# A change to a kernel

A Trainium2 kernel in raw Bass. Each change is traced through the code before it is run; then its result is given, and at the end why.

## The inputs

From the reference program:

~~~python
kernel_name = 'mk_rec_standalone_d1_rec_r8_f6c60e'
_drawn_inputs = setup_inputs
def setup_inputs(seed: int=0):
    np.random.seed(seed)
    _w = jnp.asarray
    def _rec_inputs():
        import jax
        import jax.numpy as jnp
        _rk = jax.random.key(seed)
        r_x = -0.000520686 + 1.00062 * jax.random.normal(jax.random.fold_in(_rk, 1), (512, 32, 32), jnp.float32)
        return r_x
    r_x = _rec_inputs()
    def _L0_rec_setup():
        import jax, jax.numpy as jnp
        import numpy as np
        def _cin(x, Ws, bs):
            B, F, D = x.shape
            h = x
            directs = []
            n_layers = len(Ws)
            for i, (W, b) in enumerate(zip(Ws, bs)):
                O = W.shape[0]
                H = h.shape[1]
                z = jnp.einsum('bhd,bmd,ohm->bod', h, x, W.reshape(O, H, F))
                z = jax.nn.relu(z + b[None, :, None])
                if i < n_layers - 1:
                    half = O // 2
                    h, direct = (z[:, :half, :], z[:, half:, :])
                else:
                    direct = z
                directs.append(direct)
            out = jnp.concatenate(directs, axis=1)
            return jnp.sum(out, axis=-1)
        key = jax.random.key(seed)
        ks = jax.random.split(key, 4)
        B, F, D = (256, 32, 32)
        x = jax.random.normal(ks[0], (B, F, D), dtype=jnp.float32)
        W0 = jax.random.normal(ks[1], (128, 32 * F), dtype=jnp.float32) * 0.05
        W1 = jax.random.normal(ks[2], (128, 64 * F), dtype=jnp.float32) * 0.05
        W2 = jax.random.normal(ks[3], (1, 64 * F), dtype=jnp.float32) * 0.05
        return {'x': x, 'W0': W0, 'b0': jnp.zeros((128,), jnp.float32), 'W1': W1, 'b1': jnp.zeros((128,), jnp.float32), 'W2': W2, 'b2': jnp.zeros((1,), jnp.float32)}
    _L0_rec_all = _L0_rec_setup()
    _L0_rec_in = {k: v for k, v in _L0_rec_all.items() if k in ('W0', 'b0', 'W1', 'b1', 'W2', 'b2')}
    del _L0_rec_all
    return {'r_x': r_x, 'L0_rec_W0': _L0_rec_in['W0'], 'L0_rec_b0': _L0_rec_in['b0'], 'L0_rec_W1': _L0_rec_in['W1'], 'L0_rec_b1': _L0_rec_in['b1'], 'L0_rec_W2': _L0_rec_in['W2'], 'L0_rec_b2': _L0_rec_in['b2']}
def setup_inputs(seed=0):
    import zlib
    import numpy as np
    out = dict(_drawn_inputs(seed))
    spreads = {'L0_rec_b0': (0.0, 0.1), 'L0_rec_b1': (0.0, 0.1)}
    factors = {}
    for name, (base, spread) in spreads.items():
        noise = np.random.default_rng([zlib.crc32(name.encode()), seed]).standard_normal(out[name].shape)
        drawn = base * np.exp(spread * noise) if base else spread * noise
        out[name] = jnp.asarray(drawn.astype(out[name].dtype))
    for name, factor in factors.items():
        out[name] = (out[name] * factor).astype(out[name].dtype)
    return out
~~~

## The kernel

This version passes the check below.

~~~python
from contextlib import ExitStack
import concourse.bass as bass
from concourse import mybir
F32 = mybir.dt.float32
F32R = mybir.dt.float32r
BF16 = mybir.dt.bfloat16
ALU = mybir.AluOpType
ACT = mybir.ActivationFunctionType
AX_X = mybir.AxisListType.X
P = 128
FIELDS = 32
D = 32
CHUNK = 512
PAIR = 2 * CHUNK
HALF = 64
T0 = 5
T1 = 16
SLOTS = T0 + T1
SYM_ROWS = 16 * FIELDS + FIELDS // 2
PARTS = 3
RING = 7
AHEAD = 4
GROUP = 4
LO_ON_VECTOR = (1, 4, 7, 9, 14, 16, 19)
LO_LAG = 2
B_PAIR = PAIR // D
LAYER2_TILE = 5
BLOCKS = PAIR // P
Q = PAIR // 4
STACKED = T0 - 1
PARTS_AT = {T0 + 5 * g + 2 * step: (step, g + 1) for g in range(3) for step in range(PARTS)}
CUTS = {T0 + 5 * g + 2 * step + 1: (step, g + 1) for g in range(3) for step in range(PARTS - 1)}
def count_lo(k, on_vector, first=0):
    return sum((s in LO_ON_VECTOR) == on_vector for s in range(first, k + 1))
class Slot:
    def __init__(self, i, k, last=False):
        first = T0 if last else 0
        self.k, self.i = k, i
        self.layer1 = k >= T0
        self.pair = i if self.layer1 else i + 1
        self.tile = k - T0 if self.layer1 else k
        self.before = T0 + SLOTS * i + (k - first)
        self.done = self.before + 1
        self.ring = (T0 + (SLOTS * i if last else 0) + k - first) % RING
        if self.layer1 and self.tile < 2:
            self.spread_free = None if isinstance(i, int) and i == 0 else self.before - 1 - (T0 - first)
        else:
            self.spread_free = self.before - 1
        self.on_vector = k in LO_ON_VECTOR
        self.stacked = k == STACKED
        self.lo = (count_lo(T0 - 1, self.on_vector) + count_lo(SLOTS - 1, self.on_vector) * i
                   + count_lo(k, self.on_vector, first))
class FirstSlot(Slot):
    def __init__(self, k):
        self.k, self.layer1, self.pair, self.tile = k, False, 0, k
        self.before, self.done = k, k + 1
        self.ring = k % RING
        self.on_vector = k in LO_ON_VECTOR
        self.stacked = k == STACKED
        self.lo = count_lo(k, self.on_vector)
def cin_kernel(nc, x, x_wrapped, x_cols, w0_straight, w0_mirrored, b0, w1, b1, w2, b2, sel, ident, pick_b, out):
    n_cols = x.shape[1]
    pairs = n_cols // PAIR
    last = pairs - 1
    q_cols = n_cols // 4
    group_cols = GROUP * Q
    samples = n_cols // D
    with ExitStack() as ctx:
        def sb(name, shape, dt=F32):
            return ctx.enter_context(nc.sbuf_tensor(name, shape, dt))
        def psum(name, shape):
            return ctx.enter_context(nc.psum_tensor(name, shape, F32))
        def sem(name):
            return ctx.enter_context(nc.semaphore(name))
        w0a = sb("w0a", [P, T0, P])
        w0b = sb("w0b", [P, T0, P])
        w1s = sb("w1s", [P, T1, P])
        w0_hi = sb("w0_hi", [P, T0, P], F32R)
        w0_lo = sb("w0_lo", [P, STACKED, P], F32R)
        w1_hi = sb("w1_hi", [P, T1, P], F32R)
        w1_lo = sb("w1_lo", [P, T1, P], F32R)
        w2s = sb("w2s", [HALF, FIELDS])
        b0s = sb("b0s", [P, 1])
        b1s = sb("b1s", [P, 1])
        b2s = sb("b2s", [P, 1])
        sels = sb("sels", [PARTS * FIELDS, T1, P], BF16)
        idents = sb("idents", [P, P])
        pick_bs = sb("pick_bs", [P, 4])
        xq = sb("xq", [P, 2, group_cols])
        xq_parts = sb("xq_parts", [P, PARTS, group_cols], BF16)
        xp = sb("xp", [PARTS * FIELDS, PAIR], BF16)
        x4 = sb("x4", [P, PAIR])
        x_shifted = sb("x_shifted", [P, T0, PAIR])
        xt = sb("xt", [P, n_cols // P * FIELDS])
        prod = sb("prod", [P, RING, PAIR])
        hi = sb("hi", [P, RING, PAIR], F32R)
        lo = sb("lo", [P, RING, PAIR], F32R)
        h1 = sb("h1", [P, PAIR])
        h2 = sb("h2", [HALF, PAIR])
        direct = sb("direct", [P, PAIR])
        sums = sb("sums", [P, samples + B_PAIR])
        v = sb("v", [P, BLOCKS * FIELDS])
        z2_in = sb("z2_in", [P, BLOCKS * pairs])
        z2 = sb("z2", [P, BLOCKS * pairs])
        res = sb("res", [P, 4, P + 1])
        xe = psum("xe", [P, 2, 2, CHUNK])
        acc0 = psum("acc0", [P, 2, CHUNK])
        acc1 = psum("acc1", [P, 2, CHUNK])
        parts_dram = nc.dram_tensor("parts_scratch", (P, PARTS, q_cols), BF16, kind="Internal").ap()
        x_shifted_zeroed = sem("x_shifted_zeroed")
        w0_loaded = sem("w0_loaded")
        w1_loaded = sem("w1_loaded")
        small_loaded = sem("small_loaded")
        final_loaded = sem("final_loaded")
        w0_summed = sem("w0_summed")
        w_hi_ready = sem("w_hi_ready")
        w_lo_ready = sem("w_lo_ready")
        xq_loaded = [sem(f"xq_loaded{place}") for place in range(2)]
        part_ready = sem("part_ready")
        rest_ready = sem("rest_ready")
        parts_stored = sem("parts_stored")
        xp_loaded = sem("xp_loaded")
        layer0_loaded = sem("layer0_loaded")
        xt_loaded = sem("xt_loaded")
        xe_ready = sem("xe_ready")
        prod_ready = sem("prod_ready")
        hi_ready = sem("hi_ready")
        lo_vector_ready = sem("lo_vector_ready")
        lo_pool_ready = sem("lo_pool_ready")
        slot_done = sem("slot_done")
        h1_ready = sem("h1_ready")
        direct0_ready = sem("direct0_ready")
        direct1_ready = sem("direct1_ready")
        h2_ready = sem("h2_ready")
        direct_summed = sem("direct_summed")
        u_ready = sem("u_ready")
        v_ready = sem("v_ready")
        z2_summed = sem("z2_summed")
        z2_ready = sem("z2_ready")
        turned = sem("turned")
        z2_final = sem("z2_final")
        res_ready = sem("res_ready")
        stored = sem("stored")
        block = ctx.enter_context(nc.Block())
        x_q = x.rearrange("m (q j i) -> j m q i", j=4, i=Q)
        parts_q = parts_dram.rearrange("(j m) r n -> r m j n", j=4)
        n_groups = pairs // GROUP
        layer0_dmas = 4 + 4 + 3
        @block.sync
        def _(sp):
            def load_xq(g):
                if g >= 2:
                    sp.wait_ge(part_ready, PARTS * (g - 1))
                for j in range(4):
                    sp.dma_start(xq[j * FIELDS:(j + 1) * FIELDS, g % 2, :].rearrange("p (q i) -> p q i", i=Q),
                                 x_q[j][:, g * GROUP:(g + 1) * GROUP, :]).then_inc(xq_loaded[g % 2], 16)
            def load_parts(q):
                for r in range(PARTS):
                    sp.dma_start(xp[r * FIELDS:(r + 1) * FIELDS, :].rearrange("p (j i) -> p j i", i=Q),
                                 parts_q[r][:, :, bass.ds(q * Q, Q)]).then_inc(xp_loaded, 16)
            def load_layer0(q):
                cols = bass.ds(q * PAIR, PAIR)
                for j in range(4):
                    rows = slice(j * FIELDS, (j + 1) * FIELDS)
                    sp.dma_start(x4[rows, :], x[:, cols]).then_inc(layer0_loaded, 16)
                    for_tiles = bass.AP(x_wrapped.tensor, j * n_cols, [[n_cols, FIELDS], [4 * n_cols, STACKED], [1, n_cols]])
                    sp.dma_start(x_shifted[rows, 0:STACKED, :], for_tiles[:, :, cols]).then_inc(layer0_loaded, 16)
                    if j < 3:
                        rest = slice(j * FIELDS, j * FIELDS + FIELDS // 2)
                        sp.dma_start(x_shifted[rest, STACKED, :], x[FIELDS // 2:, cols]).then_inc(layer0_loaded, 16)
            sp.wait_ge(x_shifted_zeroed, 1)
            load_layer0(0)
            sp.dma_start(w0a[:, :, :], w0_straight).then_inc(w0_loaded, 16)
            sp.dma_start(w0b[:, :, :], w0_mirrored).then_inc(w0_loaded, 16)
            load_xq(0)
            sp.dma_start(w1s[:, :, :], w1).then_inc(w1_loaded, 16)
            sp.dma_start(b0s[:, :], b0).then_inc(small_loaded, 16)
            sp.dma_start(b1s[:, :], b1).then_inc(small_loaded, 16)
            sp.dma_start(w2s[:, :], w2.rearrange("a (h m) -> (a h) m", m=FIELDS)).then_inc(small_loaded, 16)
            sp.dma_start(b2s[:, :], b2).then_inc(small_loaded, 16)
            sp.dma_start(sels[:, :, :], sel).then_inc(small_loaded, 16)
            sp.wait_ge(parts_stored, 16)
            load_parts(0)
            sp.wait_ge(prod_ready, T0)
            load_layer0(1)
            load_xq(1)
            load_xq(2)
            sp.dma_start(xt[:, :], x_cols).then_inc(xt_loaded, 16)
            sp.dma_start(idents[:, :], ident).then_inc(final_loaded, 16)
            sp.dma_start(pick_bs[:, :], pick_b).then_inc(final_loaded, 16)
            load_xq(3)
            def refill(q):
                sp.wait_ge(prod_ready, T0 + SLOTS * (q - 2) + T0)
                load_layer0(q)
                sp.wait_ge(xe_ready, T1 * (q - 1))
                load_parts(q - 1)
            refill(2)
            sp.wait_ge(parts_stored, 16 * n_groups)
            with sp.Fori(3, pairs) as q:
                refill(q)
            sp.wait_ge(xe_ready, T1 * last)
            load_parts(last)
            sp.wait_ge(res_ready, 9)
            sp.dma_start(out.rearrange("(q r) c -> q r c", r=4), res[:, :, :]).then_inc(stored, 16)
            sp.wait_ge(stored, 16)
        @block.tensor
        def _(pe):
            def spread(slot):
                if slot.tile == 0:
                    pe.wait_ge(xp_loaded, 16 * PARTS * (slot.pair + 1))
                if slot.spread_free is not None:
                    pe.wait_ge(prod_ready, slot.spread_free)
                for c in range(2):
                    mm = pe.matmul(xe[:, slot.tile % 2, c, :], sels[:, slot.tile, :], xp[:, c * CHUNK:(c + 1) * CHUNK],
                                   start=True, stop=True)
                mm.then_inc(xe_ready, 1)
            def contract(slot, c):
                acc = acc1 if slot.layer1 else acc0
                w_hi, w_lo, tiles = (w1_hi, w1_lo, T1) if slot.layer1 else (w0_hi, w0_lo, T0)
                cols = slice(c * CHUNK, (c + 1) * CHUNK)
                if c == 0:
                    pe.wait_ge(hi_ready, slot.done)
                    if slot.stacked:
                        pe.wait_ge(lo_vector_ready if slot.on_vector else lo_pool_ready, slot.lo)
                first, final = slot.tile == 0, slot.tile == tiles - 1
                if slot.stacked:
                    mm = pe.matmul(acc[:, c, :], w_hi[:, slot.tile, :], hi[:, slot.ring, cols], start=False, stop=True)
                    if c == 1:
                        mm.then_inc(slot_done, 1)
                    return
                pe.matmul(acc[:, c, :], w_hi[:, slot.tile, :], hi[:, slot.ring, cols], start=first, stop=False)
                pe.matmul(acc[:, c, :], w_lo[:, slot.tile, :], hi[:, slot.ring, cols], start=False, stop=False)
                if c == 0:
                    pe.wait_ge(lo_vector_ready if slot.on_vector else lo_pool_ready, slot.lo)
                mm = pe.matmul(acc[:, c, :], w_hi[:, slot.tile, :], lo[:, slot.ring, cols], start=False, stop=final)
                if c == 1:
                    mm.then_inc(slot_done, 1)
            def layer2(i, place, free):
                pe.wait_ge(prod_ready, free)
                pe.wait_ge(h2_ready, i + 1)
                for a in range(BLOCKS):
                    mm = pe.matmul(xe[:, place, 0, a * FIELDS:(a + 1) * FIELDS], h2[:, a * P:(a + 1) * P], w2s[:, :],
                                   start=True, stop=True)
                mm.then_inc(u_ready, 1)
            def body(i, is_first=False, is_last=False, before_last=False):
                first_k = T0 if is_last else 0
                slots = [Slot(i, k, is_last) for k in range(first_k, SLOTS)]
                after = [] if is_last else [Slot(i + 1, k, before_last) for k in range(T0 if before_last else 0, SLOTS)]
                ahead = slots[AHEAD:] + after[:AHEAD]
                for n, slot in enumerate(slots):
                    if slot.k == 0:
                        pe.wait_ge(h1_ready, 2 * (i + 1))
                        pe.wait_ge(direct0_ready, i + 1)
                    if slot.k == T0 and not is_first:
                        pe.wait_ge(direct1_ready, i)
                        pe.wait_ge(h2_ready, i)
                    if n < len(ahead) and ahead[n].layer1:
                        if slot.layer1 and slot.tile == LAYER2_TILE + 1 and not is_first:
                            pe.wait_ge(v_ready, i)
                        spread(ahead[n])
                    for c in range(2):
                        contract(slot, c)
                    if slot.layer1 and slot.tile == LAYER2_TILE and not is_first:
                        layer2(i - 1, (slot.tile + 1 + AHEAD) % 2, slot.done + AHEAD - 1)
            pe.wait_ge(w_hi_ready, 1)
            pe.wait_ge(w_lo_ready, 2)
            opening = [FirstSlot(k) for k in range(T0)]
            for slot in opening:
                for c in range(2):
                    contract(slot, c)
            pe.wait_ge(w_hi_ready, 2)
            pe.wait_ge(w_lo_ready, 3)
            pe.wait_ge(small_loaded, 16 * 5)
            body(0, is_first=True)
            with pe.Fori(1, last - 1) as i:
                body(i)
            body(last - 1, before_last=True)
            body(last, is_last=True)
            layer2(last, 0, T0 + SLOTS * last + T1)
            pe.wait_ge(final_loaded, 32)
            pe.wait_ge(direct_summed, pairs + 1)
            for r in range(4):
                if r >= 2:
                    pe.wait_ge(res_ready, 2 * (r - 1))
                for half in range(2):
                    rows = slice(half * HALF, (half + 1) * HALF)
                    start = half * B_PAIR + r
                    mm = pe.transpose((acc0, acc1)[half][:, r % 2, 0:HALF],
                                      sums[rows, start:start + samples - 3:4], idents[rows, rows])
                mm.then_inc(turned, 1)
            pe.wait_ge(z2_ready, 1)
            pe.matmul(xe[:, 1, 0, 0:4], z2[:, :], pick_bs[:, :], start=True, stop=True).then_inc(z2_final, 1)
        @block.vector
        def _(dve):
            dve.memset(x_shifted[:, STACKED, :], 0.0).then_inc(x_shifted_zeroed, 1)
            def cut(step, g):
                dve.wait_ge(part_ready, PARTS * g + step + 1)
                dve.tensor_tensor(xq[:, g % 2, :], xq[:, g % 2, :], xq_parts[:, step, :], ALU.subtract).then_inc(rest_ready, 1)
            dve.wait_ge(w0_loaded, 32)
            dve.tensor_tensor(w0a[:, :, :], w0a[:, :, :], w0b[:, :, :], ALU.add).then_inc(w0_summed, 1)
            dve.wait_ge(w_hi_ready, 1)
            dve.tensor_tensor(w0_lo[:, :, :], w0a[:, 0:STACKED, :], w0_hi[:, 0:STACKED, :].bitcast(F32), ALU.subtract).then_inc(w_lo_ready, 1)
            mid = slice(FIELDS, 2 * FIELDS)
            dve.tensor_tensor(w0_hi[mid, STACKED, :], w0a[mid, STACKED, :], w0_hi[mid, STACKED, :].bitcast(F32),
                              ALU.subtract).then_inc(w_lo_ready, 1)
            def multiply(slot):
                if not isinstance(slot.done, int) or slot.done > RING:
                    dve.wait_ge(slot_done, slot.done - RING)
                if slot.layer1:
                    dve.wait_ge(xe_ready, T1 * slot.pair + slot.tile + 1)
                    spread = xe[:, slot.tile % 2, :, :].rearrange("p c n -> p (c n)")
                    dve.tensor_tensor(prod[:, slot.ring, :], spread, h1[:, :], ALU.mult).then_inc(prod_ready, 1)
                else:
                    dve.tensor_tensor(prod[:, slot.ring, :], x_shifted[:, slot.tile, :], x4[:, :],
                                      ALU.mult).then_inc(prod_ready, 1)
            def make_lo(slot):
                dve.wait_ge(hi_ready, slot.done)
                rows = slice(2 * FIELDS, 3 * FIELDS) if slot.stacked else slice(0, P)
                to = hi if slot.stacked else lo
                dve.tensor_tensor(to[rows, slot.ring, :], prod[rows, slot.ring, :], hi[rows, slot.ring, :].bitcast(F32),
                                  ALU.subtract).then_inc(lo_vector_ready, 1)
            def slots_of(slots, after):
                for n, slot in enumerate(slots):
                    multiply(slot)
                    if n >= LO_LAG and slots[n - LO_LAG].on_vector:
                        make_lo(slots[n - LO_LAG])
                    after(slot)
                for slot in slots[-LO_LAG:]:
                    if slot.on_vector:
                        make_lo(slot)
            def sum_direct(i, rows):
                dve.tensor_reduce(sums[rows, bass.ds(i * B_PAIR, B_PAIR)],
                                  direct[rows, :].rearrange("p (b d) -> p b d", d=D), AX_X, ALU.add).then_inc(direct_summed, 1)
            def layer2(i, place):
                dve.wait_ge(u_ready, i + 1)
                dve.tensor_tensor(v[:, :], xe[:, place, 0, 0:BLOCKS * FIELDS],
                                  xt[:, bass.ds(i * (BLOCKS * FIELDS), BLOCKS * FIELDS)], ALU.mult).then_inc(v_ready, 1)
                dve.wait_ge(v_ready, i + 1)
                dve.tensor_reduce(z2_in[:, bass.ds(i * BLOCKS, BLOCKS)], v[:, :].rearrange("p (a m) -> p a m", m=FIELDS),
                                  AX_X, ALU.add).then_inc(z2_summed, 1)
            def body(i, is_first=False, is_last=False):
                def after(slot):
                    if slot.k == T0 - 1:
                        dve.wait_ge(h1_ready, 2 * (i + 1))
                    if is_first and slot.k in CUTS:
                        cut(*CUTS[slot.k])
                    if slot.layer1 and slot.tile == LAYER2_TILE + AHEAD:
                        dve.wait_ge(direct0_ready, i + 1)
                        if not is_first:
                            dve.wait_ge(direct1_ready, i)
                        sum_direct(i, slice(0, HALF) if is_first else slice(0, P))
                        if not is_first:
                            layer2(i - 1, (slot.tile + 1) % 2)
                if is_last:
                    dve.wait_ge(h1_ready, 2 * (i + 1))
                else:
                    dve.wait_ge(layer0_loaded, 16 * layer0_dmas * (i + 2))
                slots_of([Slot(i, k, is_last) for k in range(T0 if is_last else 0, SLOTS)], after)
            dve.wait_ge(layer0_loaded, 16 * layer0_dmas)
            slots_of([FirstSlot(k) for k in range(T0)], lambda slot: None)
            cut(0, 0)
            dve.wait_ge(w_hi_ready, 2)
            dve.tensor_tensor(w1_lo[:, :, :], w1s[:, :, :], w1_hi[:, :, :].bitcast(F32), ALU.subtract).then_inc(w_lo_ready, 1)
            cut(1, 0)
            body(0, is_first=True)
            dve.wait_ge(xt_loaded, 16)
            with dve.Fori(1, last) as i:
                body(i)
            body(last, is_last=True)
            dve.wait_ge(direct1_ready, pairs)
            sum_direct(pairs, slice(HALF, P))
            layer2(last, 0)
            for r in range(4):
                dve.wait_ge(turned, r + 1)
                for half, acc in enumerate((acc0, acc1)):
                    dve.tensor_copy(res[:, r, half * HALF:(half + 1) * HALF], acc[:, r % 2, 0:HALF]).then_inc(res_ready, 1)
            dve.wait_ge(z2_final, 1)
            dve.tensor_copy(res[:, :, P:P + 1], xe[:, 1, 0, 0:4].rearrange("p (r a) -> p r a", a=1)).then_inc(res_ready, 1)
        @block.gpsimd
        def _(pool):
            def slots_of(slots):
                for slot in slots:
                    if not slot.on_vector:
                        pool.wait_ge(hi_ready, slot.done)
                        pool.tensor_tensor(lo[:, slot.ring, :], prod[:, slot.ring, :], hi[:, slot.ring, :].bitcast(F32),
                                           ALU.subtract).then_inc(lo_pool_ready, 1)
            slots_of([FirstSlot(k) for k in range(T0)])
            with pool.Fori(0, last) as i:
                slots_of([Slot(i, k) for k in range(SLOTS)])
            slots_of([Slot(last, k, True) for k in range(T0, SLOTS)])
        @block.scalar
        def _(act):
            def part(step, g):
                if step:
                    act.wait_ge(rest_ready, step + 2 * g)
                else:
                    act.wait_ge(xq_loaded[g % 2], 64 * (g // 2 + 1))
                    if g:
                        act.wait_ge(parts_stored, 16 * g)
                act.activation(xq_parts[:, step, :], xq[:, g % 2, :], ACT.Copy).then_inc(part_ready, 1)
            def store_parts(g):
                act.wait_ge(part_ready, PARTS * (g + 1))
                act.dma_start(parts_dram[:, :, g * group_cols:(g + 1) * group_cols], xq_parts[:, :, :]).then_inc(parts_stored, 16)
            act.wait_ge(w0_summed, 1)
            act.activation(w0_hi[:, :, :], w0a[:, :, :], ACT.Copy).then_inc(w_hi_ready, 1)
            def make_hi(slot):
                act.wait_ge(prod_ready, slot.done)
                act.activation(hi[:, slot.ring, :], prod[:, slot.ring, :], ACT.Copy).then_inc(hi_ready, 1)
            def leave_layer0(i, done, is_first=False):
                act.wait_ge(slot_done, done)
                if not is_first:
                    act.wait_ge(prod_ready, T0 + SLOTS * i)
                for half in range(2):
                    act.activation(h1[half * HALF:(half + 1) * HALF, :],
                                   acc0[0:HALF, :, :].rearrange("p c n -> p (c n)"), ACT.Relu,
                                   bias=b0s[0:HALF, :]).then_inc(h1_ready, 1)
                if not is_first:
                    act.wait_ge(direct_summed, i)
                act.activation(direct[0:HALF, :], acc0[HALF:P, :, :].rearrange("p c n -> p (c n)"), ACT.Relu,
                               bias=b0s[HALF:P, :]).then_inc(direct0_ready, 1)
            def leave_layer1(i, done):
                act.wait_ge(slot_done, done)
                act.wait_ge(direct_summed, i + 1)
                act.activation(h2[:, :], acc1[0:HALF, :, :].rearrange("p c n -> p (c n)"), ACT.Relu,
                               bias=b1s[0:HALF, :]).then_inc(h2_ready, 1)
                act.activation(direct[HALF:P, :], acc1[HALF:P, :, :].rearrange("p c n -> p (c n)"), ACT.Relu,
                               bias=b1s[HALF:P, :]).then_inc(direct1_ready, 1)
            def body(i, is_first=False, is_last=False):
                leave_layer0(i, T0 if is_first else T0 + SLOTS * (i - 1) + T0, is_first)
                for slot in [Slot(i, k, is_last) for k in range(T0 if is_last else 0, SLOTS)]:
                    make_hi(slot)
                    if not is_first and slot.k == (T0 if is_last else T0 - 2):
                        leave_layer1(i - 1, T0 + SLOTS * i)
                    if is_first and slot.k - 1 in PARTS_AT and PARTS_AT[slot.k - 1][0] == PARTS - 1:
                        store_parts(PARTS_AT[slot.k - 1][1])
                    if is_first and slot.k in PARTS_AT:
                        part(*PARTS_AT[slot.k])
            for k in range(T0):
                make_hi(FirstSlot(k))
                if k == 1:
                    part(0, 0)
            act.wait_ge(w1_loaded, 16)
            act.activation(w1_hi[:, :, :], w1s[:, :, :], ACT.Copy).then_inc(w_hi_ready, 1)
            part(1, 0)
            part(2, 0)
            store_parts(0)
            act.wait_ge(small_loaded, 16 * 5)
            body(0, is_first=True)
            with act.Fori(1, last) as i:
                body(i)
            body(last, is_last=True)
            leave_layer1(last, T0 + SLOTS * last + T1)
            act.wait_ge(z2_summed, pairs)
            act.activation(z2[:, :], z2_in[:, :], ACT.Relu, bias=b2s[:, :]).then_inc(z2_ready, 1)
def kernel(r_x, L0_rec_W0, L0_rec_b0, L0_rec_W1, L0_rec_b1, L0_rec_W2, L0_rec_b2):
    import numpy as np
    import ml_dtypes
    import concourse.bacc as bacc
    from concourse.bass_utils import run_bass_kernel_spmd
    samples, fields, d = r_x.shape
    x = np.ascontiguousarray(np.asarray(r_x).transpose(1, 0, 2)).reshape(fields, samples * d)
    x_cols = np.ascontiguousarray(x.reshape(fields, -1, P).transpose(2, 1, 0)).reshape(P, -1)
    w0 = np.asarray(L0_rec_W0).reshape(P, fields, fields)
    straight = np.zeros((P, T0, P), w0.dtype)
    mirrored = np.zeros((P, T0, P), w0.dtype)
    for s in range(17):
        m = np.arange(fields if s < 16 else fields // 2)
        for copy in range(3 if s == 16 else 1):
            rows = (s % 4 + copy) * fields + m
            straight[rows, s // 4] = w0[:, m, (m + s) % fields].T
            if s:
                mirrored[rows, s // 4] = w0[:, (m + s) % fields, m].T
    w1 = np.asarray(L0_rec_W1).reshape(P, HALF, T1, 2).transpose(3, 1, 2, 0)
    w1 = np.ascontiguousarray(w1).reshape(P, T1, P)
    sel = np.zeros((PARTS, fields, T1, P), np.float32)
    for t in range(T1):
        for half in range(2):
            sel[:, 2 * t + half, t, half * HALF:(half + 1) * HALF] = 1
    sel = sel.reshape(PARTS * fields, T1, P).astype(ml_dtypes.bfloat16)
    ident = np.eye(P, dtype=np.float32)
    pick_b = np.repeat(np.eye(4, dtype=np.float32), d, axis=0)
    arrays = {
        "x": x, "x_wrapped": np.concatenate([x, x[:fields // 2]]), "x_cols": x_cols, "w0_straight": straight, "w0_mirrored": mirrored,
        "b0": np.asarray(L0_rec_b0).reshape(P, 1), "w1": w1, "b1": np.asarray(L0_rec_b1).reshape(P, 1),
        "w2": np.asarray(L0_rec_W2), "b2": np.ascontiguousarray(np.broadcast_to(np.asarray(L0_rec_b2).reshape(1, 1), (P, 1))),
        "sel": sel, "ident": ident, "pick_b": pick_b,
    }
    nc = bacc.Bacc("TRN2", target_bir_lowering=False, num_devices=1)
    ins = {n: nc.dram_tensor(f"in_{n}", v.shape, mybir.dt.from_np(v.dtype), kind="ExternalInput").ap()
           for n, v in arrays.items()}
    out = nc.dram_tensor("out_0", (samples, P + 1), F32, kind="ExternalOutput").ap()
    cin_kernel(nc, *ins.values(), out)
    r = run_bass_kernel_spmd(nc, [{f"in_{n}": v for n, v in arrays.items()}], core_ids=[0])
    return r.results[0]["out_0"]
~~~

## The check

Each version is built for the chip and then run in the instruction-level simulator with its race detector on. The run must end, and the outputs must be finite and agree with the reference within bounds. A version can fail by a data race, a semaphore race, a deadlock, NaN or inf, wrong values, a read of memory that it has not written, or a refusal by the build. The simulator fills memory that was never written with NaN and refuses most reads of bytes that still belong to an earlier tile.

## Change 1, to the kernel above

~~~diff
--- before.py
+++ after.py
@@ -20,7 +20,6 @@
 PARTS = 3
 RING = 7
 AHEAD = 4
-GROUP = 4
 LO_ON_VECTOR = (1, 4, 7, 9, 14, 16, 19)
 LO_LAG = 2
 B_PAIR = PAIR // D
@@ -28,8 +27,10 @@
 BLOCKS = PAIR // P
 Q = PAIR // 4
 STACKED = T0 - 1
-PARTS_AT = {T0 + 5 * g + 2 * step: (step, g + 1) for g in range(3) for step in range(PARTS)}
-CUTS = {T0 + 5 * g + 2 * step + 1: (step, g + 1) for g in range(3) for step in range(PARTS - 1)}
+ROUND_AT = {6: 0, 9: 1, 12: 2}
+REST_AT = {7: 0, 10: 1}
+DIRECT0_AT = 18
+H2_AT, DIRECT1_AT = 3, 4
 def count_lo(k, on_vector, first=0):
     return sum((s in LO_ON_VECTOR) == on_vector for s in range(first, k + 1))
 class Slot:
@@ -63,7 +64,6 @@
     pairs = n_cols // PAIR
     last = pairs - 1
     q_cols = n_cols // 4
-    group_cols = GROUP * Q
     samples = n_cols // D
     with ExitStack() as ctx:
         def sb(name, shape, dt=F32):
@@ -86,8 +86,9 @@
         sels = sb("sels", [PARTS * FIELDS, T1, P], BF16)
         idents = sb("idents", [P, P])
         pick_bs = sb("pick_bs", [P, 4])
-        xq = sb("xq", [P, 2, group_cols])
-        xq_parts = sb("xq_parts", [P, PARTS, group_cols], BF16)
+        xq = sb("xq", [P, Q])
+        xq_parts = sb("xq_parts", [P, PARTS, Q], BF16)
+        x_rest = sb("x_rest", [PARTS * FIELDS, PAIR])
         xp = sb("xp", [PARTS * FIELDS, PAIR], BF16)
         x4 = sb("x4", [P, PAIR])
         x_shifted = sb("x_shifted", [P, T0, PAIR])
@@ -107,15 +108,17 @@
         acc0 = psum("acc0", [P, 2, CHUNK])
         acc1 = psum("acc1", [P, 2, CHUNK])
         parts_dram = nc.dram_tensor("parts_scratch", (P, PARTS, q_cols), BF16, kind="Internal").ap()
-        x_shifted_zeroed = sem("x_shifted_zeroed")
         w0_loaded = sem("w0_loaded")
         w1_loaded = sem("w1_loaded")
         small_loaded = sem("small_loaded")
+        sel_loaded = sem("sel_loaded")
         final_loaded = sem("final_loaded")
         w0_summed = sem("w0_summed")
         w_hi_ready = sem("w_hi_ready")
         w_lo_ready = sem("w_lo_ready")
-        xq_loaded = [sem(f"xq_loaded{place}") for place in range(2)]
+        first_part_ready = sem("first_part_ready")
+        first_rest_ready = sem("first_rest_ready")
+        xq_loaded = sem("xq_loaded")
         part_ready = sem("part_ready")
         rest_ready = sem("rest_ready")
         parts_stored = sem("parts_stored")
@@ -144,70 +147,58 @@
         block = ctx.enter_context(nc.Block())
         x_q = x.rearrange("m (q j i) -> j m q i", j=4, i=Q)
         parts_q = parts_dram.rearrange("(j m) r n -> r m j n", j=4)
-        n_groups = pairs // GROUP
-        layer0_dmas = 4 + 4 + 3
+        layer0_dmas = 1 + 4 + 1
+        x4_source = bass.AP(x.tensor, 0, [[0, 4], [n_cols, FIELDS], [1, n_cols]])
+        last_source = bass.AP(x_wrapped.tensor, FIELDS // 2 * n_cols, [[0, 4], [n_cols, FIELDS], [1, n_cols]])
         @block.sync
         def _(sp):
-            def load_xq(g):
-                if g >= 2:
-                    sp.wait_ge(part_ready, PARTS * (g - 1))
-                for j in range(4):
-                    sp.dma_start(xq[j * FIELDS:(j + 1) * FIELDS, g % 2, :].rearrange("p (q i) -> p q i", i=Q),
-                                 x_q[j][:, g * GROUP:(g + 1) * GROUP, :]).then_inc(xq_loaded[g % 2], 16)
+            def load_xq(q):
+                sp.dma_start(xq[:, :], x_q[:, :, bass.ds(q, 1), :]).then_inc(xq_loaded, 16)
             def load_parts(q):
+                sp.wait_ge(parts_stored, 16 * q)
+                sp.wait_ge(xe_ready, T1 * q)
                 for r in range(PARTS):
                     sp.dma_start(xp[r * FIELDS:(r + 1) * FIELDS, :].rearrange("p (j i) -> p j i", i=Q),
                                  parts_q[r][:, :, bass.ds(q * Q, Q)]).then_inc(xp_loaded, 16)
             def load_layer0(q):
                 cols = bass.ds(q * PAIR, PAIR)
+                sp.dma_start(x4[:, :], x4_source[:, :, cols]).then_inc(layer0_loaded, 16)
                 for j in range(4):
                     rows = slice(j * FIELDS, (j + 1) * FIELDS)
-                    sp.dma_start(x4[rows, :], x[:, cols]).then_inc(layer0_loaded, 16)
                     for_tiles = bass.AP(x_wrapped.tensor, j * n_cols, [[n_cols, FIELDS], [4 * n_cols, STACKED], [1, n_cols]])
                     sp.dma_start(x_shifted[rows, 0:STACKED, :], for_tiles[:, :, cols]).then_inc(layer0_loaded, 16)
-                    if j < 3:
-                        rest = slice(j * FIELDS, j * FIELDS + FIELDS // 2)
-                        sp.dma_start(x_shifted[rest, STACKED, :], x[FIELDS // 2:, cols]).then_inc(layer0_loaded, 16)
-            sp.wait_ge(x_shifted_zeroed, 1)
+                sp.dma_start(x_shifted[:, STACKED, :], last_source[:, :, cols]).then_inc(layer0_loaded, 16)
+            def refill(q):
+                sp.wait_ge(prod_ready, T0 + SLOTS * (q - 2) + T0)
+                load_layer0(q)
+                sp.wait_ge(part_ready, PARTS * (q - 1))
+                load_xq(q)
+                load_parts(q - 1)
             load_layer0(0)
-            sp.dma_start(w0a[:, :, :], w0_straight).then_inc(w0_loaded, 16)
-            sp.dma_start(w0b[:, :, :], w0_mirrored).then_inc(w0_loaded, 16)
-            load_xq(0)
-            sp.dma_start(w1s[:, :, :], w1).then_inc(w1_loaded, 16)
-            sp.dma_start(b0s[:, :], b0).then_inc(small_loaded, 16)
+            load_xq(1)
             sp.dma_start(b1s[:, :], b1).then_inc(small_loaded, 16)
             sp.dma_start(w2s[:, :], w2.rearrange("a (h m) -> (a h) m", m=FIELDS)).then_inc(small_loaded, 16)
             sp.dma_start(b2s[:, :], b2).then_inc(small_loaded, 16)
-            sp.dma_start(sels[:, :, :], sel).then_inc(small_loaded, 16)
-            sp.wait_ge(parts_stored, 16)
-            load_parts(0)
             sp.wait_ge(prod_ready, T0)
+            sp.wait_ge(first_rest_ready, 1)
             load_layer0(1)
-            load_xq(1)
-            load_xq(2)
             sp.dma_start(xt[:, :], x_cols).then_inc(xt_loaded, 16)
             sp.dma_start(idents[:, :], ident).then_inc(final_loaded, 16)
             sp.dma_start(pick_bs[:, :], pick_b).then_inc(final_loaded, 16)
-            load_xq(3)
-            def refill(q):
-                sp.wait_ge(prod_ready, T0 + SLOTS * (q - 2) + T0)
-                load_layer0(q)
-                sp.wait_ge(xe_ready, T1 * (q - 1))
-                load_parts(q - 1)
-            refill(2)
-            sp.wait_ge(parts_stored, 16 * n_groups)
-            with sp.Fori(3, pairs) as q:
+            with sp.Fori(2, pairs) as q:
                 refill(q)
-            sp.wait_ge(xe_ready, T1 * last)
             load_parts(last)
-            sp.wait_ge(res_ready, 9)
+            sp.wait_ge(res_ready, 3)
             sp.dma_start(out.rearrange("(q r) c -> q r c", r=4), res[:, :, :]).then_inc(stored, 16)
             sp.wait_ge(stored, 16)
         @block.tensor
         def _(pe):
             def spread(slot):
                 if slot.tile == 0:
-                    pe.wait_ge(xp_loaded, 16 * PARTS * (slot.pair + 1))
+                    if isinstance(slot.pair, int) and slot.pair == 0:
+                        pe.wait_ge(first_part_ready, 4)
+                    else:
+                        pe.wait_ge(xp_loaded, 16 * PARTS * slot.pair)
                 if slot.spread_free is not None:
                     pe.wait_ge(prod_ready, slot.spread_free)
                 for c in range(2):
@@ -242,6 +233,14 @@
                     mm = pe.matmul(xe[:, place, 0, a * FIELDS:(a + 1) * FIELDS], h2[:, a * P:(a + 1) * P], w2s[:, :],
                                    start=True, stop=True)
                 mm.then_inc(u_ready, 1)
+            def turn(half, summed):
+                pe.wait_ge(direct_summed, summed)
+                rows = slice(half * HALF, (half + 1) * HALF)
+                for r in range(4):
+                    start = half * B_PAIR + r
+                    mm = pe.transpose((acc0, acc1)[half][:, 0, r * HALF:(r + 1) * HALF],
+                                      sums[rows, start:start + samples - 3:4], idents[rows, rows])
+                mm.then_inc(turned, 1)
             def body(i, is_first=False, is_last=False, before_last=False):
                 first_k = T0 if is_last else 0
                 slots = [Slot(i, k, is_last) for k in range(first_k, SLOTS)]
@@ -254,6 +253,8 @@
                     if slot.k == T0 and not is_first:
                         pe.wait_ge(direct1_ready, i)
                         pe.wait_ge(h2_ready, i)
+                    if is_last and slot.k == SLOTS - 1:
+                        turn(0, pairs)
                     if n < len(ahead) and ahead[n].layer1:
                         if slot.layer1 and slot.tile == LAYER2_TILE + 1 and not is_first:
                             pe.wait_ge(v_ready, i)
@@ -268,41 +269,24 @@
             for slot in opening:
                 for c in range(2):
                     contract(slot, c)
-            pe.wait_ge(w_hi_ready, 2)
-            pe.wait_ge(w_lo_ready, 3)
-            pe.wait_ge(small_loaded, 16 * 5)
+            pe.wait_ge(w_hi_ready, 3)
+            pe.wait_ge(w_lo_ready, 4)
+            pe.wait_ge(sel_loaded, 16)
             body(0, is_first=True)
             with pe.Fori(1, last - 1) as i:
                 body(i)
             body(last - 1, before_last=True)
+            pe.wait_ge(final_loaded, 32)
             body(last, is_last=True)
             layer2(last, 0, T0 + SLOTS * last + T1)
-            pe.wait_ge(final_loaded, 32)
-            pe.wait_ge(direct_summed, pairs + 1)
-            for r in range(4):
-                if r >= 2:
-                    pe.wait_ge(res_ready, 2 * (r - 1))
-                for half in range(2):
-                    rows = slice(half * HALF, (half + 1) * HALF)
-                    start = half * B_PAIR + r
-                    mm = pe.transpose((acc0, acc1)[half][:, r % 2, 0:HALF],
-                                      sums[rows, start:start + samples - 3:4], idents[rows, rows])
-                mm.then_inc(turned, 1)
+            turn(1, pairs + 1)
             pe.wait_ge(z2_ready, 1)
             pe.matmul(xe[:, 1, 0, 0:4], z2[:, :], pick_bs[:, :], start=True, stop=True).then_inc(z2_final, 1)
         @block.vector
         def _(dve):
-            dve.memset(x_shifted[:, STACKED, :], 0.0).then_inc(x_shifted_zeroed, 1)
-            def cut(step, g):
-                dve.wait_ge(part_ready, PARTS * g + step + 1)
-                dve.tensor_tensor(xq[:, g % 2, :], xq[:, g % 2, :], xq_parts[:, step, :], ALU.subtract).then_inc(rest_ready, 1)
-            dve.wait_ge(w0_loaded, 32)
-            dve.tensor_tensor(w0a[:, :, :], w0a[:, :, :], w0b[:, :, :], ALU.add).then_inc(w0_summed, 1)
-            dve.wait_ge(w_hi_ready, 1)
-            dve.tensor_tensor(w0_lo[:, :, :], w0a[:, 0:STACKED, :], w0_hi[:, 0:STACKED, :].bitcast(F32), ALU.subtract).then_inc(w_lo_ready, 1)
-            mid = slice(FIELDS, 2 * FIELDS)
-            dve.tensor_tensor(w0_hi[mid, STACKED, :], w0a[mid, STACKED, :], w0_hi[mid, STACKED, :].bitcast(F32),
-                              ALU.subtract).then_inc(w_lo_ready, 1)
+            def take_off(step, q):
+                dve.wait_ge(part_ready, PARTS * (q - 1) + step + 1)
+                dve.tensor_tensor(xq[:, :], xq[:, :], xq_parts[:, step, :], ALU.subtract).then_inc(rest_ready, 1)
             def multiply(slot):
                 if not isinstance(slot.done, int) or slot.done > RING:
                     dve.wait_ge(slot_done, slot.done - RING)
@@ -342,8 +326,8 @@
                 def after(slot):
                     if slot.k == T0 - 1:
                         dve.wait_ge(h1_ready, 2 * (i + 1))
-                    if is_first and slot.k in CUTS:
-                        cut(*CUTS[slot.k])
+                    if not is_last and slot.k in REST_AT:
+                        take_off(REST_AT[slot.k], i + 1)
                     if slot.layer1 and slot.tile == LAYER2_TILE + AHEAD:
                         dve.wait_ge(direct0_ready, i + 1)
                         if not is_first:
@@ -356,12 +340,25 @@
                 else:
                     dve.wait_ge(layer0_loaded, 16 * layer0_dmas * (i + 2))
                 slots_of([Slot(i, k, is_last) for k in range(T0 if is_last else 0, SLOTS)], after)
+            def after_first(slot):
+                if slot.k == 1:
+                    dve.wait_ge(w0_loaded, 32)
+                    dve.tensor_tensor(w0a[:, :, :], w0a[:, :, :], w0b[:, :, :], ALU.add).then_inc(w0_summed, 1)
+                if slot.k == 2:
+                    dve.wait_ge(first_part_ready, 1)
+                    dve.tensor_tensor(x_rest[:, :], x4[0:PARTS * FIELDS, :], xp[:, :], ALU.subtract).then_inc(first_rest_ready, 1)
+                if slot.k == 3:
+                    dve.wait_ge(w_hi_ready, 1)
+                    dve.tensor_tensor(w0_lo[:, :, :], w0a[:, 0:STACKED, :], w0_hi[:, 0:STACKED, :].bitcast(F32),
+                                      ALU.subtract).then_inc(w_lo_ready, 1)
+                    mid = slice(FIELDS, 2 * FIELDS)
+                    dve.tensor_tensor(w0_hi[mid, STACKED, :], w0a[mid, STACKED, :], w0_hi[mid, STACKED, :].bitcast(F32),
+                                      ALU.subtract).then_inc(w_lo_ready, 1)
             dve.wait_ge(layer0_loaded, 16 * layer0_dmas)
-            slots_of([FirstSlot(k) for k in range(T0)], lambda slot: None)
-            cut(0, 0)
-            dve.wait_ge(w_hi_ready, 2)
-            dve.tensor_tensor(w1_lo[:, :, :], w1s[:, :, :], w1_hi[:, :, :].bitcast(F32), ALU.subtract).then_inc(w_lo_ready, 1)
-            cut(1, 0)
+            slots_of([FirstSlot(k) for k in range(T0)], after_first)
+            third = slice(2 * FIELDS, 3 * FIELDS)
+            dve.wait_ge(first_part_ready, 2)
+            dve.tensor_tensor(x_rest[third, :], x_rest[third, :], xp[third, :], ALU.subtract).then_inc(first_rest_ready, 1)
             body(0, is_first=True)
             dve.wait_ge(xt_loaded, 16)
             with dve.Fori(1, last) as i:
@@ -370,10 +367,8 @@
             dve.wait_ge(direct1_ready, pairs)
             sum_direct(pairs, slice(HALF, P))
             layer2(last, 0)
-            for r in range(4):
-                dve.wait_ge(turned, r + 1)
-                for half, acc in enumerate((acc0, acc1)):
-                    dve.tensor_copy(res[:, r, half * HALF:(half + 1) * HALF], acc[:, r % 2, 0:HALF]).then_inc(res_ready, 1)
+            dve.wait_ge(turned, 2)
+            dve.tensor_copy(res[:, :, HALF:P], acc1[:, 0, 0:4 * HALF].rearrange("p (r a) -> p r a", a=HALF)).then_inc(res_ready, 1)
             dve.wait_ge(z2_final, 1)
             dve.tensor_copy(res[:, :, P:P + 1], xe[:, 1, 0, 0:4].rearrange("p (r a) -> p r a", a=1)).then_inc(res_ready, 1)
         @block.gpsimd
@@ -385,71 +380,104 @@
                         pool.tensor_tensor(lo[:, slot.ring, :], prod[:, slot.ring, :], hi[:, slot.ring, :].bitcast(F32),
                                            ALU.subtract).then_inc(lo_pool_ready, 1)
             slots_of([FirstSlot(k) for k in range(T0)])
+            for half in range(2):
+                tiles = slice(half * T1 // 2, (half + 1) * T1 // 2)
+                pool.wait_ge(w_hi_ready, 2 + half)
+                pool.tensor_tensor(w1_lo[:, tiles, :], w1s[:, tiles, :], w1_hi[:, tiles, :].bitcast(F32),
+                                   ALU.subtract).then_inc(w_lo_ready, 1)
             with pool.Fori(0, last) as i:
                 slots_of([Slot(i, k) for k in range(SLOTS)])
             slots_of([Slot(last, k, True) for k in range(T0, SLOTS)])
         @block.scalar
         def _(act):
-            def part(step, g):
+            act.dma_start(w0a[:, :, :], w0_straight).then_inc(w0_loaded, 16)
+            act.dma_start(w0b[:, :, :], w0_mirrored).then_inc(w0_loaded, 16)
+            act.dma_start(sels[:, :, :], sel).then_inc(sel_loaded, 16)
+            act.dma_start(w1s[:, :, :], w1).then_inc(w1_loaded, 16)
+            act.dma_start(b0s[:, :], b0).then_inc(small_loaded, 16)
+            def part(step, q):
                 if step:
-                    act.wait_ge(rest_ready, step + 2 * g)
+                    act.wait_ge(rest_ready, 2 * (q - 1) + step)
                 else:
-                    act.wait_ge(xq_loaded[g % 2], 64 * (g // 2 + 1))
-                    if g:
-                        act.wait_ge(parts_stored, 16 * g)
-                act.activation(xq_parts[:, step, :], xq[:, g % 2, :], ACT.Copy).then_inc(part_ready, 1)
-            def store_parts(g):
-                act.wait_ge(part_ready, PARTS * (g + 1))
-                act.dma_start(parts_dram[:, :, g * group_cols:(g + 1) * group_cols], xq_parts[:, :, :]).then_inc(parts_stored, 16)
-            act.wait_ge(w0_summed, 1)
-            act.activation(w0_hi[:, :, :], w0a[:, :, :], ACT.Copy).then_inc(w_hi_ready, 1)
+                    act.wait_ge(xq_loaded, 16 * q)
+                    if not isinstance(q, int) or q > 1:
+                        act.wait_ge(parts_stored, 16 * (q - 1))
+                act.activation(xq_parts[:, step, :], xq[:, :], ACT.Copy).then_inc(part_ready, 1)
+            def store_parts(q):
+                act.wait_ge(part_ready, PARTS * q)
+                act.dma_start(parts_dram[:, :, bass.ds(q * Q, Q)], xq_parts[:, :, :]).then_inc(parts_stored, 16)
             def make_hi(slot):
                 act.wait_ge(prod_ready, slot.done)
                 act.activation(hi[:, slot.ring, :], prod[:, slot.ring, :], ACT.Copy).then_inc(hi_ready, 1)
-            def leave_layer0(i, done, is_first=False):
+            def leave_hidden0(i, half, is_first=False):
+                if half == 0 and not is_first:
+                    act.wait_ge(prod_ready, T0 + SLOTS * i)
+                act.activation(h1[half * HALF:(half + 1) * HALF, :], acc0[0:HALF, :, :].rearrange("p c n -> p (c n)"),
+                               ACT.Relu, bias=b0s[0:HALF, :]).then_inc(h1_ready, 1)
+            def leave_direct0(i, done):
                 act.wait_ge(slot_done, done)
-                if not is_first:
-                    act.wait_ge(prod_ready, T0 + SLOTS * i)
-                for half in range(2):
-                    act.activation(h1[half * HALF:(half + 1) * HALF, :],
-                                   acc0[0:HALF, :, :].rearrange("p c n -> p (c n)"), ACT.Relu,
-                                   bias=b0s[0:HALF, :]).then_inc(h1_ready, 1)
-                if not is_first:
+                if not isinstance(i, int) or i > 0:
                     act.wait_ge(direct_summed, i)
                 act.activation(direct[0:HALF, :], acc0[HALF:P, :, :].rearrange("p c n -> p (c n)"), ACT.Relu,
                                bias=b0s[HALF:P, :]).then_inc(direct0_ready, 1)
-            def leave_layer1(i, done):
+            def leave_hidden1(i, done):
                 act.wait_ge(slot_done, done)
-                act.wait_ge(direct_summed, i + 1)
                 act.activation(h2[:, :], acc1[0:HALF, :, :].rearrange("p c n -> p (c n)"), ACT.Relu,
                                bias=b1s[0:HALF, :]).then_inc(h2_ready, 1)
+            def leave_direct1(i):
+                act.wait_ge(direct_summed, i + 1)
                 act.activation(direct[HALF:P, :], acc1[HALF:P, :, :].rearrange("p c n -> p (c n)"), ACT.Relu,
                                bias=b1s[HALF:P, :]).then_inc(direct1_ready, 1)
             def body(i, is_first=False, is_last=False):
-                leave_layer0(i, T0 if is_first else T0 + SLOTS * (i - 1) + T0, is_first)
-                for slot in [Slot(i, k, is_last) for k in range(T0 if is_last else 0, SLOTS)]:
+                first_k = T0 if is_last else 0
+                if is_first or is_last:
+                    leave_hidden0(i, 0, is_first)
+                    leave_hidden0(i, 1, is_first)
+                for slot in [Slot(i, k, is_last) for k in range(first_k, SLOTS)]:
                     make_hi(slot)
-                    if not is_first and slot.k == (T0 if is_last else T0 - 2):
-                        leave_layer1(i - 1, T0 + SLOTS * i)
-                    if is_first and slot.k - 1 in PARTS_AT and PARTS_AT[slot.k - 1][0] == PARTS - 1:
-                        store_parts(PARTS_AT[slot.k - 1][1])
-                    if is_first and slot.k in PARTS_AT:
-                        part(*PARTS_AT[slot.k])
-            for k in range(T0):
-                make_hi(FirstSlot(k))
-                if k == 1:
-                    part(0, 0)
+                    if not (is_first or is_last) and slot.k < 2:
+                        leave_hidden0(i, slot.k)
+                    if not is_first and slot.k == (T0 if is_last else H2_AT):
+                        leave_hidden1(i - 1, T0 + SLOTS * i)
+                    if not is_first and slot.k == (T0 + 1 if is_last else DIRECT1_AT):
+                        leave_direct1(i - 1)
+                    if not is_last:
+                        if slot.k in ROUND_AT:
+                            part(ROUND_AT[slot.k], i + 1)
+                            if ROUND_AT[slot.k] == PARTS - 1:
+                                store_parts(i + 1)
+                        if slot.k == DIRECT0_AT:
+                            leave_direct0(i + 1, T0 + SLOTS * i + T0)
+            second, third = slice(FIELDS, 2 * FIELDS), slice(2 * FIELDS, PARTS * FIELDS)
+            act.wait_ge(layer0_loaded, 16 * layer0_dmas)
+            act.activation(xp[:, :], x4[0:PARTS * FIELDS, :], ACT.Copy).then_inc(first_part_ready, 1)
+            make_hi(FirstSlot(0))
+            act.wait_ge(w0_summed, 1)
+            act.activation(w0_hi[:, :, :], w0a[:, :, :], ACT.Copy).then_inc(w_hi_ready, 1)
+            make_hi(FirstSlot(1))
+            make_hi(FirstSlot(2))
+            act.wait_ge(first_rest_ready, 1)
+            act.activation(xp[third, :], x_rest[third, :], ACT.Copy).then_inc(first_part_ready, 1)
+            make_hi(FirstSlot(3))
+            act.activation(xp[second, :], x_rest[second, :], ACT.Copy).then_inc(first_part_ready, 1)
+            make_hi(FirstSlot(4))
+            act.wait_ge(first_rest_ready, 2)
+            act.activation(xp[third, :], x_rest[third, :], ACT.Copy).then_inc(first_part_ready, 1)
             act.wait_ge(w1_loaded, 16)
-            act.activation(w1_hi[:, :, :], w1s[:, :, :], ACT.Copy).then_inc(w_hi_ready, 1)
-            part(1, 0)
-            part(2, 0)
-            store_parts(0)
-            act.wait_ge(small_loaded, 16 * 5)
+            for half in range(2):
+                tiles = slice(half * T1 // 2, (half + 1) * T1 // 2)
+                act.activation(w1_hi[:, tiles, :], w1s[:, tiles, :], ACT.Copy).then_inc(w_hi_ready, 1)
+            act.wait_ge(small_loaded, 16 * 4)
+            leave_direct0(0, T0)
             body(0, is_first=True)
             with act.Fori(1, last) as i:
                 body(i)
             body(last, is_last=True)
-            leave_layer1(last, T0 + SLOTS * last + T1)
+            act.wait_ge(turned, 1)
+            act.activation(res[:, :, 0:HALF], acc0[:, 0, 0:4 * HALF].rearrange("p (r a) -> p r a", a=HALF),
+                           ACT.Copy).then_inc(res_ready, 1)
+            leave_hidden1(last, T0 + SLOTS * last + T1)
+            leave_direct1(last)
             act.wait_ge(z2_summed, pairs)
             act.activation(z2[:, :], z2_in[:, :], ACT.Relu, bias=b2s[:, :]).then_inc(z2_ready, 1)
 def kernel(r_x, L0_rec_W0, L0_rec_b0, L0_rec_W1, L0_rec_b1, L0_rec_W2, L0_rec_b2):
~~~

### Trace

1. The diff, in its order.
 - Constants: `GROUP`, `PARTS_AT` and `CUTS` go. `ROUND_AT`, `REST_AT`, `DIRECT0_AT=18`, `H2_AT=3` and `DIRECT1_AT=4` come.
 - Buffers: `xq` becomes [P,Q], `xq_parts` becomes [P,3,Q], and `x_rest` [96,PAIR] is new.
 - Semaphores: `x_shifted_zeroed` goes. `sel_loaded`, `first_part_ready` and `first_rest_ready` come, and `xq_loaded` is now a single semaphore.
 - SP: layer 0 loads use 6 DMAs, two of them with zero-step sources. `load_xq` and `load_parts` run per pair. The final wait is `res_ready` 3.
 - PE: pair 0 waits for `first_part_ready` 4. `turn(0)` moves inside the last body, and the `small_loaded` wait goes.
 - DVE: the memset goes, `take_off` runs in each body but the last, and the weight work is interleaved with the opening.
 - Pool: now makes `w1_lo`. ACT: issues five loads, makes pair 0's parts, and splits the `leave_*` work.

2. Sizes: n_cols=16384, pairs=16, last=15, Q=256. `xq` shrinks from 8192 to 1024 bytes and `xq_parts` from 6144 to 1536. `x_rest` adds 4096, so the total falls.

3. Does dropping the memset leave unwritten rows? `last_source` starts at row 16 of `x_wrapped` and takes 32 rows, 16..47 of 48, four times. All 128 partitions of tile 4 are written. Rows m>=16 and group 3 now hold finite x instead of 0. Their weights stay zero: `np.zeros`, with `m` limited to 16 and `copy` to 3. Their `w0_hi` and the mid remainder are therefore 0, and values are unchanged.

4. Are the DMA shapes legal? `x4[:, :]` is [128,1024] and its source is [4,32,1024]. `xq[:, :]` is [128,256] and its source is [4,32,1,256]. Element counts and order agree, with partition 32j+m on both sides, and the SBUF partition stays in dim 0. The Trainium skill allows a source to repeat. It does not say whether the builder wants equal ranks, so a small doubt remains.

5. Opening, ACT and DVE. ACT waits `layer0_loaded` 96, writes `xp` (fp 1), then makes hi(0).
 - It next waits `w0_summed`, which DVE gives after k=1 once `w0_loaded` reaches 32; ACT issued those loads before any wait.
 - DVE after k=2 waits fp 1 and gives `first_rest_ready` 1. After k=3 it waits `w_hi_ready` 1, which ACT gives after hi(0).
 - ACT makes hi(1) and hi(2), waits fr 1, and writes xp[third] (fp 2). It makes hi(3), writes xp[second] (fp 3), and makes hi(4).
 - DVE finishes its slots, waits fp 2 and gives fr 2. ACT writes xp[third] (fp 4). No cycle.

6. Values of pair 0. xp[0:32] is bf16(x), and xp[second] is bf16(x−p1). xp[third] is p2 at first; then `x_rest[third]` loses p2 and becomes p3. That matches `sel`'s (part, field) rows. Starts 32 and 64 with 32 rows stay in one quadrant. Both DVE reads of `x_rest[third]` and `xp[third]` start in the same quadrant.

7. Same-engine read-after-write on `x_rest`: the second subtraction waits fp 2, which ACT gives only after its fr 1 wait. That closes it. Can load_layer0(1) overwrite `x4` under ACT's read? SP waits fr 1, and DVE gave it after fp 1. Its `layer0_loaded` increments likewise follow ACT's wait for 96.

8. Can Pool's increments of `w_lo_ready` meet PE's wait for 2? Pool waits `w_hi_ready` 2. ACT gives that after `make_hi(FirstSlot(4))`, which needs `prod_ready` 5. DVE's multiply(4) follows both DVE `w_lo_ready` increments on a strict FIFO. Pool's increments therefore come third and fourth. Its two halves are tiles 0:8 and 8:16, waiting for 2 and 3, and PE then waits for 3 and 4.

9. The removed PE wait on `small_loaded`: `w2s` is read in `layer2` after `h2_ready`, and ACT waited `small_loaded` 64 (three SP loads plus b0s) before that. `sels` has its own wait. Closed.

10. Parts chain, q=1 in body 0. ACT part 0 follows hi(6) and needs `xq_loaded` 16. DVE takes off after k=7 (`part_ready` 1). Part 1 comes at 9, take-off at 10 (`part_ready` 2), part 2 and the store at 12 (`part_ready` 3).
 - SP refill(2) waits `prod_ready` 10, loads layer 0, waits `part_ready` 3, loads xq(2), then waits `parts_stored` 16 and `xe_ready` 16 and loads xp. `xp_loaded` reaches 48, what PE wants for pair 1.
 - Middle, q=8: body 7 makes `part_ready` 24 and `parts_stored` 128. refill(9) waits 24 and 128, and `xp_loaded` becomes 384=48·8.
 - Last: body 14 stores pair 15 (240). `load_parts(15)` waits `xe_ready` 240, reached at PE k=16 of body 14. The spread at k=17 then waits `xp_loaded` 720.
 - DVE body 14 wants `layer0_loaded` 96·16, exactly the sixteen loads. `xq_parts` is reused only after `parts_stored` 16(q−1).

11. Is `acc0` overwritten before its readers finish? In body i ACT reads the hidden half after hi(0) and hi(1). It read the direct half at k=18 of body i−1. PE at k=0 waits `h1_ready` 2(i+1) and `direct0_ready` i+1. hi(1) needs only DVE products and slots at least seven back, so nothing cycles. `h1` is rewritten only after `prod_ready` T0+21i.

12. `direct`: leave_direct0(i+1) waits `direct_summed` i+1, given at k=14 of body i. leave_direct1(i−1) waits i, and DVE's k=14 sum waits `direct1_ready` i, made at k=4. For i=0 only the lower half is summed. `h2` is rewritten after all of body i−1's `slot_done`, past the layer 2 matmuls that read it.

13. Ending. PE at k=20 of body 15 waits `direct_summed` 16. DVE gives it at k=14, after `direct0_ready` 16 and `h1_ready` 32, so `acc0`'s readers are done. `direct1_ready` 15 comes at ACT k=6; no cycle. Four transposes fill columns 0..255 of one bank. Each clears written-bits but not data, which the Trainium skill's PSUM page calls fine because nothing accumulates. `acc1`'s open groups lie in other banks. `idents` is waited for before the body.

14. ACT copies `acc0` after `turned` 1, then leaves layer 1. `turn(1)` waits `direct_summed` 17, after `direct1_ready` 16, so both ACT reads of `acc1` precede it. DVE waits `turned` 2. Even if the strided writes to `res` were judged as whole ranges, ACT's comes earlier: direct1 follows it on ACT, and DVE waited on that. Increments of `res_ready` are 1+2=3, matching SP.

15. No fault survives. The riskiest new sharing is `w_lo_ready` with two producers, closed by `act.wait_ge(prod_ready, slot.done)` in hi(4) ahead of `w1_hi`. Next is `turn(0)` on `acc0`, closed by `pe.wait_ge(direct_summed, summed)`. The remaining doubt is the builder's view of unequal DMA ranks, so the forecast is a pass.

Verdict before the run: it passes the check (chance of passing: 84 in 100).

### Result

The version passed the check.

## Why change 1 passed

A near version deadlocked:

~~~text
DeadlockException: Deadlock detected!
simulate(): machine quiescent with 27 timeline(s) still parked — deadlock:
  core 0 I-144: parked on SemWait { wait: SyncWait { sync_type: semaphore, id: 134, ant_name: Some("res_ready"), wait_mode: sem_ge_imm, wait_value: Some(3), wait_reg: None }, receive_overhead_ns: 0 }
  core 0 I-1501: parked on SemWait { wait: SyncWait { sync_type: semaphore, id: 117, ant_name: Some("xe_ready"), wait_mode: sem_ge_imm, wait_value: Some(245), wait_reg: None }, receive_overhead_ns: 7 }
[cut]
~~~

From that version to this one:

~~~diff
--- before.py
+++ after.py
@@ -438,7 +438,7 @@
                     if not (is_first or is_last) and slot.k < 2:
                         leave_hidden0(i, slot.k)
-                    if not is_first and slot.k == first_k + H2_AT:
+                    if not is_first and slot.k == (T0 if is_last else H2_AT):
                         leave_hidden1(i - 1, T0 + SLOTS * i)
-                    if not is_first and slot.k == first_k + DIRECT1_AT:
+                    if not is_first and slot.k == (T0 + 1 if is_last else DIRECT1_AT):
                         leave_direct1(i - 1)
                     if not is_last:
~~~

The easy break is in the last body, where ACT must free `acc1` before PE reuses it. At `slot.k == T0` PE waits `pe.wait_ge(direct1_ready, i)` with i=15, and only then spreads `ahead[0]`, which is k=9, tile 4. Tiles 0 to 3 (k=5 to 8) were spread at the end of body 14.

ACT's leave calls follow `make_hi(slot)`, which needs `prod_ready` for that slot. They may therefore hang only on k=5 to 8. `T0 + 1 if is_last else DIRECT1_AT` gives k=6, whose product needs tile 1 only, so ACT reaches it and PE goes on.

In the near version `first_k + DIRECT1_AT` is 5+4=9. ACT wants the product of k=9, DVE wants tile 4 for it, and PE will not spread tile 4 before `direct1_ready` 15. The message fits: `xe_ready` 245 = 16·15+4+1 is DVE's wait for tile 4, and SP's `res_ready` 3 is only downstream. The PE and ACT waits are in the cut part, so their role comes from the code. `first_k + H2_AT` = 8 could still run, so the direct line closes the cycle. In middle bodies `first_k` is 0 and both versions agree.

The deciding rule, from the code: each engine runs its list in order, so the release must not need a tile spread after it.

On a chip. No chip run of this version is shown, and a pass in the simulator leaves that open.

The trace in hindsight. The forecast was right. Step 10 got nearest to the deciding count by placing pair 15's first spread at k=17 of body 14. Step 13 noted that `direct1_ready` 15 comes at ACT k=6 with "no cycle", which is true, but weighed it for the ending only. PE's `slot.k == T0` wait against the spread of k=9 was never traced, and step 15 named `w_lo_ready` as the riskiest sharing instead. The result settles step 4's doubt: the build accepts the DMA sources of unequal rank. No step rested on left-out lines.

To carry over. When evacuation work is hung on slot numbers and one body starts at a later slot, check that the slot it hangs on was spread before the wait that the evacuation releases; here that means fewer than `AHEAD` slots into the last body.
